# A change to a kernel

A Trainium2 kernel in Tile for eight cores. Each change is traced through the code before it is run; then its result is given, and at the end why.

## The inputs

From the reference program:

~~~python
kernel_name = 'mk_adj_preln_d1_adj_r2_91aaea'
~~~

The reference program's inputs, by name, type and shape, before any split over the cores:

~~~text
x: bfloat16 [32, 256, 128]
adj: bfloat16 [32, 256, 256]
L0_gnn_w_se: bfloat16 [3, 128]
L0_gnn_b_se: bfloat16 [3]
L0_gnn_conv1_w: bfloat16 [128, 128, 1]
L0_gnn_bn1_g: bfloat16 [128]
L0_gnn_bn1_b: bfloat16 [128]
L0_gnn_bn1_m: bfloat16 [128]
L0_gnn_bn1_v: bfloat16 [128]
L0_gnn_conv2_w: bfloat16 [128, 128, 17]
L0_gnn_bn2_g: bfloat16 [128]
L0_gnn_bn2_b: bfloat16 [128]
L0_gnn_bn2_m: bfloat16 [128]
L0_gnn_bn2_v: bfloat16 [128]
L0_gnn_w_msg: bfloat16 [128, 128]
L0_gnn_b_msg: bfloat16 [128]
L0_gnn_w_ih: bfloat16 [384, 256]
L0_gnn_b_ih: bfloat16 [384]
L0_gnn_w_hh: bfloat16 [384, 128]
L0_gnn_b_hh: bfloat16 [384]
~~~

## The kernel

This version passes the check below.

~~~python
from concourse import mybir
from concourse.libnrt import logical_to_physical_core_id, PhysicalAddress
from concourse.replica_groups import get_dma_mask_from_physical
N_CORES = 8
BF = mybir.dt.bfloat16
F32 = mybir.dt.float32
ACT = mybir.ActivationFunctionType
ALU = mybir.AluOpType
EPS = 1e-5
NG = 4
PADW = 272
TAPS = 17
ZW = 32
W8 = ("core_a", "core_b", "hbm")
def input_shard_spec():
    return {"x": (W8, None, None), "adj": (W8, None, None)}
def kernel(tc, ins, outs):
    nc = tc.nc
    out = outs[0]
    x, adj = ins["x"], ins["adj"]
    PE, A, V, G, S = nc.tensor, nc.scalar, nc.vector, nc.gpsimd, nc.sync
    def inp(name):
        return ins["L0_gnn_" + name]
    def col(ap, t=None):
        if t is None:
            return ap[:].rearrange("(p o) -> p o", o=1)
        return ap[:].rearrange("(t p) -> p t", p=128)
    with (
        tc.sbuf_pool(name="const", bufs=1) as const,
        tc.psum_pool(name="psum", bufs=8) as psum,
        tc.manual_schedule(),
    ):
        def sb(shape, name, dt=BF):
            return const.tile(shape, dt, name=name)
        def bank(shape, dt=F32):
            return psum.tile(shape, dt, name="bank", tag="bank")
        ident = sb([128, 128], "ident")
        e0 = sb([128, 128], "e0")
        warm = sb([128, 512], "warm")
        x_nat = sb([128, NG, 2, 128], "x_nat")
        adj_nat = sb([128, NG, 2, 256], "adj_nat")
        w2n = sb([128, 128, TAPS], "w2n")
        w2s = sb([128, 128, TAPS], "w2s")
        w2t = sb([128, TAPS, 128], "w2t")
        wc1 = sb([128, 128], "wc1")
        wmg = sb([128, 128], "wmg")
        wse = sb([3, 128], "wse")
        wc1t = sb([128, 128], "wc1t")
        wmgt = sb([128, 128], "wmgt")
        wset = sb([128, 2, 3], "wset")
        wih = sb([128, 3, 256], "wih")
        whh = sb([128, 3, 128], "whh")
        wiht = sb([128, 6, 128], "wiht")
        whht = sb([128, 3, 128], "whht")
        bn = [sb([128, 4], "bnp%d" % i) for i in range(2)]
        rsd = [sb([128, 1], "rsd%d" % i, F32) for i in range(2)]
        bsc = [sb([128, 1], "bsc%d" % i, F32) for i in range(2)]
        bsh = [sb([128, 1], "bsh%d" % i, F32) for i in range(2)]
        bih = sb([128, 3], "bih")
        bhh = sb([128, 3], "bhh")
        brz = sb([128, 2], "brz", F32)
        bhn = sb([128, 1], "bhn", F32)
        bnn = sb([128, 1], "bnn", F32)
        bms = sb([128, 131], "bms")
        junk = sb([1, 8], "junk", F32)
        eps = sb([128, 1], "eps", F32)
        h0 = sb([128, NG, PADW], "h0")
        h1 = sb([128, NG, PADW], "h1")
        hn = sb([128, NG, 2, 128], "hn")
        Z = sb([128, 2, (NG + 1) * ZW], "Z")
        sp = sb([128, 2, NG, 3], "sp", F32)
        sq = sb([128, 2, NG], "sq", F32)
        ab = sb([128, 2, 256], "ab")
        recv = sb([128, N_CORES, NG, 256], "recv")
        ob = sb([128, NG, 2, 128], "ob")
        def xh(g0):
            return x[g0:g0 + 2].rearrange("g (p c) d -> p g c d", c=2)
        def ah(g0):
            return adj[g0:g0 + 2].rearrange("g (p c) m -> p g c m", c=2)
        w2d = inp("conv2_w")
        S.dma_start(x_nat[:, 0:2], xh(0))
        A.dma_start(wc1[:], inp("conv1_w")[:].rearrange("o i k -> o (i k)"))
        S.dma_start(w2n[:, 0:64], w2d[:, 0:64])
        A.dma_start(bn[1][:, 0:1], col(inp("bn2_v")))
        S.dma_start(bn[1][:, 1:2], col(inp("bn2_g")))
        A.dma_start(w2n[:, 64:128], w2d[:, 64:128])
        S.dma_start(x_nat[:, 2:4], xh(2))
        S.dma_start(wmg[:], inp("w_msg")[:])
        S.dma_start(wse[:], inp("w_se")[:])
        S.dma_start(adj_nat[:, 0:2], ah(0))
        S.dma_start(adj_nat[:, 2:4], ah(2))
        S.dma_start(wih[:], inp("w_ih")[:].rearrange("(t p) i -> p t i", p=128))
        S.dma_start(whh[:], inp("w_hh")[:].rearrange("(t p) i -> p t i", p=128))
        V.memset(warm[:], 0.0)
        V.memset(junk[:], 0.0)
        V.memset(eps[:], EPS)
        V.memset(ident[:], 1.0)
        V.memset(e0[:], 0.0)
        V.memset(e0[0:1, :], 1.0)
        V.memset(bms[:], 0.0)
        for t in (h0, h1):
            V.memset(t[:, :, 0:8], 0.0)
            V.memset(t[:, :, 264:272], 0.0)
        V.memset(Z[:], 0.0)
        zv = Z[:].rearrange("p c (g k) -> p c g k", k=ZW)[:, :, 0:NG]
        V.memset(zv[:, :, :, 18:20], -1.0)
        A.activation(junk[:], junk[:], ACT.Sqrt)
        for k, nm in enumerate("vgmb"):
            G.dma_start(bn[0][:, k:k + 1], col(inp("bn1_" + nm)))
        G.affine_select(
            out=ident[:], in_=ident[:], pattern=[[-1, 128]], compare_op=ALU.is_equal,
            fill=0.0, base=0, channel_multiplier=1,
        )
        wps = bank([128, 512])
        for _ in range(15):
            PE.matmul(wps[:], warm[:, 0:128], warm[:], start=True, stop=True)
        def ln_stats(hf):
            st = sb([128, 4, 6], "st%d" % hf, F32)
            mv = sb([128, 4, 2], "mv%d" % hf, F32)
            xs = x_nat[:, 2 * hf:2 * hf + 2].rearrange("p g c d -> p (g c) d")
            for k in range(4):
                V.bn_stats(st[:, k], xs[:, k])
            for k in range(4):
                V.bn_aggr(mv[:, k], st[:, k])
            return mv
        def ln_rstd(hf, mv):
            rs = sb([128, 4], "rs%d" % hf, F32)
            sd = sb([128, 4], "sd%d" % hf, F32)
            A.activation(sd[:], mv[:, :, 1], ACT.Sqrt, bias=eps[:])
            V.reciprocal(rs[:], sd[:])
            return rs
        def ln_norm(hf, mv, rs, k):
            V.tensor_scalar(hn[:, 2 * hf + k // 2, k % 2], x_nat[:, 2 * hf + k // 2, k % 2],
                            mv[:, k, 0:1], rs[:, k:k + 1], ALU.subtract, ALU.mult)
        def bn_rstd(i):
            sd = sb([128, 1], "bsd%d" % i, F32)
            A.activation(sd[:], bn[i][:, 0:1], ACT.Sqrt, bias=eps[:])
            V.reciprocal(rsd[i][:], sd[:])
        def bn_scale(i):
            V.tensor_tensor(bsc[i][:], rsd[i][:], bn[i][:, 1:2], ALU.mult)
        def bn_shift(i):
            tmp = sb([128, 1], "bnt%d" % i, F32)
            V.tensor_tensor(tmp[:], bsc[i][:], bn[i][:, 2:3], ALU.mult)
            V.tensor_tensor(bsh[i][:], bn[i][:, 3:4], tmp[:], ALU.subtract)
        def h_tr(ps, g):
            for c in range(2):
                PE.transpose(ps[:, g % 2, c], hn[:, g, c], ident[:])
        def h_relu(ps, g):
            A.activation(h0[:, g, 8:264].rearrange("d (p c) -> d c p", c=2), ps[:, g % 2], ACT.Relu)
        mv0 = ln_stats(0)
        bn_rstd(1)
        rs0 = ln_rstd(0, mv0)
        G.dma_start(bms[0:1, 128:131], inp("b_se")[:].rearrange("(o d) -> o d", o=1))
        G.dma_start(bms[0:1, 0:128], inp("b_msg")[:].rearrange("(o d) -> o d", o=1))
        bn_scale(1)
        for k in range(4):
            ln_norm(0, mv0, rs0, k)
        V.tensor_scalar(w2s[:, 0:64], w2n[:, 0:64], bsc[1][:], None, ALU.mult)
        V.tensor_scalar(w2s[:, 64:128], w2n[:, 64:128], bsc[1][:], None, ALU.mult)
        wt = bank([128, 4, 128], BF)
        PE.transpose(wt[:, 0], wc1[:], ident[:])
        V.tensor_copy(wc1t[:], wt[:, 0])
        hps = bank([128, 2, 2, 128], BF)
        h_tr(hps, 0)
        h_relu(hps, 0)
        h_tr(hps, 1)
        h_relu(hps, 1)
        bn_rstd(0)
        for k, nm in ((2, "m"), (3, "b")):
            G.dma_start(bn[1][:, k:k + 1], col(inp("bn2_" + nm)))
        bn_scale(0)
        bn_shift(0)
        def conv1(hf):
            ps = bank([128, 2, 256])
            PE.matmul(ps[:], wc1t[:], h0[:, 2 * hf:2 * hf + 2, 8:264], start=True, stop=True)
            A.activation(h1[:, 2 * hf:2 * hf + 2, 8:264], ps[:], ACT.Relu, bias=bsh[0][:], scale=bsc[0][:])
        def w2_tr(k0, k1):
            ps = bank([128, 8, 128], BF)
            for k in range(k0, k1):
                PE.transpose(ps[:, k - k0], w2s[:, :, k], ident[:])
            return ps[:, 0:k1 - k0]
        pa = w2_tr(0, 6)
        V.tensor_copy(w2t[:, 0:6], pa)
        conv1(0)
        pb = w2_tr(6, 12)
        V.tensor_copy(w2t[:, 6:12], pb)
        pc = w2_tr(12, 17)
        A.copy(w2t[:, 12:17], pc)
        mv1 = ln_stats(1)
        rs1 = ln_rstd(1, mv1)
        A.activation(junk[:], junk[:], ACT.Tanh)
        G.dma_start(bih[:], col(inp("b_ih"), 3))
        G.dma_start(bhh[:], col(inp("b_hh"), 3))
        for k in range(4):
            ln_norm(1, mv1, rs1, k)
        PE.transpose(wt[:, 1], wmg[:], ident[:])
        PE.transpose(wt[:, 2, 0:4][:, 0:3], wse[:], ident[0:3, 0:3])
        A.copy(wmgt[:], wt[:, 1])
        for j in range(2):
            A.copy(wset[:, j], wt[:, 2, 0:3])
        def mask_tr(hf):
            mk = bank([128, 2, 2, 2, 128], BF)
            for g in range(2):
                a = adj_nat[:, 2 * hf + g].rearrange("p c (q k) -> p c k q", k=2)
                for mc in range(2):
                    for c in range(2):
                        PE.transpose(mk[:, g, mc, c], a[:, c, mc], ident[:])
            return mk
        def chunk(t, g, c, pad=8):
            return t[:, g, pad:pad + 256].rearrange("d (p c) -> d c p", c=2)[:, c]
        def conv2_mm(ps, gs, taps):
            for k in taps:
                if k < 0:
                    PE.matmul(ps, ident[:], h0[:, gs, 8:264], start=True, stop=False)
                else:
                    PE.matmul(ps, w2t[:, k], h1[:, gs, k:k + 256], start=False, stop=k == TAPS - 1)
        mk = [None, None]
        msg = [sb([128, 2, 2, 128], "msg%d" % i) for i in range(2)]
        def msg_mm(hf):
            ps = bank([128, 2, 2, 128])
            for g in range(2):
                for c in range(2):
                    PE.matmul(ps[:, g, c], chunk(h0, 2 * hf + g, c), wmgt[:], start=g + c == 0, stop=False)
            PE.matmul(ps[:].rearrange("p g c d -> p (g c) d"), e0[:],
                      bms[:, 0:128].unsqueeze(1).to_broadcast([128, 4, 128]), start=False, stop=True)
            A.activation(msg[hf][:], ps[:], ACT.Relu)
        c2a = bank([128, 2, 256])
        conv2_mm(c2a[:], slice(0, 2), range(-1, 7))
        mk[0] = mask_tr(0)
        hps = bank([128, 2, 2, 128], BF)
        h_tr(hps, 2)
        h_relu(hps, 2)
        h_tr(hps, 3)
        h_relu(hps, 3)
        conv2_mm(c2a[:], slice(0, 2), range(7, 14))
        conv1(1)
        sps = bank([128, 2, NG, 2, 3])
        for c in range(2):
            for g in range(NG):
                PE.matmul(sps[:, c, g], chunk(h0, g, c), wset[:], start=g + c == 0, stop=False)
        PE.matmul(sps[:].rearrange("p c g s r -> p (c g s) r"), e0[:],
                  bms[:, 128:131].unsqueeze(1).to_broadcast([128, 16, 3]), start=False, stop=True)
        conv2_mm(c2a[:], slice(0, 2), range(14, 17))
        s6 = sps[:].rearrange("p c g s r -> p c g (s r)")
        V.tensor_copy(zv[:, :, :, 3:9], s6)
        A.activation(sp[:], s6[:, :, :, 0:3], ACT.Square, scale=0.5 ** 0.5)
        V.tensor_tensor(zv[:, :, :, 0:3], s6[:, :, :, 0:3], zv[:, :, :, 3:6], ALU.subtract)
        V.tensor_reduce(sq[:], sp[:], mybir.AxisListType.X, ALU.add)
        V.tensor_tensor(zv[:, :, :, 9:12], s6[:, :, :, 0:3], zv[:, :, :, 3:6], ALU.subtract)
        V.tensor_copy(zv[:, :, :, 15], sq[:])
        V.tensor_copy(zv[:, :, :, 21], sq[:])
        V.tensor_tensor(zv[:, :, :, 16], sq[:], zv[:, :, :, 15], ALU.subtract)
        V.tensor_tensor(zv[:, :, :, 22], sq[:], zv[:, :, :, 15], ALU.subtract)
        bn_shift(1)
        xc = sb([128, NG, 256], "xc")
        A.activation(xc[:, 0:2], c2a[:], ACT.Relu, bias=bsh[1][:])
        msg_mm(0)
        mk[1] = mask_tr(1)
        zp = bank([128, 2, 2, 128], BF)
        for w in range(2):
            for c in range(2):
                PE.transpose(zp[:, w, c], Z[:, c, 3 * w:3 * w + 128], ident[:])
        V.tensor_copy(ab[:], zp[:].rearrange("k w c p -> k w (c p)"))
        msg_mm(1)
        G.tensor_scalar(whh[:, 2], whh[:, 2], 0.5, None, ALU.mult)
        G.tensor_tensor(brz[:], bih[:, 0:2], bhh[:, 0:2], ALU.add)
        G.tensor_scalar(brz[:], brz[:], 0.5, None, ALU.mult)
        G.tensor_scalar(bhn[:], bhh[:, 2:3], 0.5, None, ALU.mult)
        G.tensor_tensor(bnn[:], bih[:, 2:3], bhn[:], ALU.add)
        ps = bank([128, 8, 128], BF)
        for t in range(3):
            for b in range(2):
                PE.transpose(ps[:, 2 * t + b], wih[:, t, b * 128:b * 128 + 128], ident[:])
        V.tensor_copy(wiht[:], ps[:, 0:6])
        ps = bank([128, 8, 128], BF)
        for t in range(3):
            PE.transpose(ps[:, t], whh[:, t], ident[:])
        V.tensor_copy(whht[:], ps[:, 0:3])
        ex = sb([128, NG, 2, 256], "ex")
        am = sb([128, NG, 2, 256], "am")
        xn = sb([128, NG, 256], "xn")
        def dist(g):
            ps = bank([128, 2, 256])
            r = slice(32 * g, 32 * g + 32)
            for mc in range(2):
                PE.matmul(ps[:, mc], ab[r, 0, mc * 128:mc * 128 + 128], ab[r, 1],
                          start=True, stop=True)
            A.activation(ex[:, g], ps[:], ACT.Exp, scale=2.0)
            V.tensor_tensor(am[:, g], ex[:, g], mk[g // 2][:, g % 2].rearrange("m a c p -> m a (c p)"), ALU.mult)
        def nmp(hf):
            ps = bank([128, 2, 256])
            for g in range(2):
                for mc in range(2):
                    PE.matmul(ps[:, g], msg[hf][:, g, mc], am[:, 2 * hf + g, mc],
                              start=mc == 0, stop=mc == 1)
            V.tensor_copy(xn[:, 2 * hf:2 * hf + 2].rearrange("d g (p c) -> d g c p", c=2),
                          ps[:].rearrange("d g (c p) -> d g c p", c=2))
        def gru_pre(gs):
            n = gs.stop - gs.start
            hh = h0[:, gs, 8:264]
            p = [bank([128, n, 256]) for _ in range(4)]
            PE.matmul(p[3][:], whht[:, 2], hh, start=True, stop=True)
            for t in range(2):
                PE.matmul(p[t][:], whht[:, t], hh, start=True, stop=False)
                PE.matmul(p[t][:], wiht[:, 2 * t + 1], xn[:, gs], start=False, stop=False)
            PE.matmul(p[2][:], whht[:, 2], hh, start=True, stop=False)
            PE.matmul(p[2][:], wiht[:, 5], xn[:, gs], start=False, stop=False)
            return p
        def gru_main(gs, p, nm):
            n = gs.stop - gs.start
            hh = h0[:, gs, 8:264]
            rp, zp, np_, p2 = p
            def t_(name):
                return sb([128, n, 256], name + nm)
            PE.matmul(rp[:], wiht[:, 0], xc[:, gs], start=False, stop=True)
            tr = t_("tr")
            A.activation(tr[:], rp[:], ACT.Tanh, bias=brz[:, 0:1], scale=0.5)
            PE.matmul(np_[:], wiht[:, 4], xc[:, gs], start=False, stop=False)
            PE.matmul(zp[:], wiht[:, 2], xc[:, gs], start=False, stop=True)
            q = t_("q")
            V.scalar_tensor_tensor(q[:], p2[:], bhn[:], tr[:], ALU.add, ALU.mult)
            tz = t_("tz")
            A.activation(tz[:], zp[:], ACT.Tanh, bias=brz[:, 1:2], scale=0.5)
            return rp, tz, np_, q
        def gru_mid(gs, np_, q, nm):
            n = gs.stop - gs.start
            PE.matmul(np_[:], ident[:], q[:], start=False, stop=True)
            nn = sb([128, n, 256], "nn" + nm)
            A.activation(nn[:], np_[:], ACT.Tanh, bias=bnn[:])
            return nn
        def gru_post(gs, tz, nn, nm):
            n = gs.stop - gs.start
            hh = h0[:, gs, 8:264]
            zc = sb([128, n, 256], "zc" + nm)
            V.tensor_scalar(zc[:], tz[:], 0.5, 0.5, ALU.mult, ALU.add)
            d = sb([128, n, 256], "d" + nm)
            V.tensor_tensor(d[:], hh, nn[:], ALU.subtract)
            e = sb([128, n, 256], "e" + nm)
            V.tensor_tensor(e[:], zc[:], d[:], ALU.mult)
            f = sb([128, n, 256], "f" + nm)
            V.tensor_tensor(f[:], nn[:], e[:], ALU.add)
            return f
        def gru_out(gs, f):
            n = gs.stop - gs.start
            po = bank([128, n, 2, 128], BF)
            for g in range(n):
                for c in range(2):
                    PE.transpose(po[:, g, c], chunk(f, g, c, 0), ident[:])
            V.tensor_tensor(ob[:, gs], po[:], x_nat[:, gs], ALU.add)
        P0, P2, P3 = slice(0, 2), slice(2, 3), slice(3, 4)
        for g in range(2):
            dist(g)
        c2b = bank([128, 1, 256])
        conv2_mm(c2b[:], P2, range(-1, 9))
        nmp(0)
        conv2_mm(c2b[:], P2, range(9, 17))
        A.activation(xc[:, P2], c2b[:], ACT.Relu, bias=bsh[1][:])
        with tc.collective(replica_groups=[list(range(N_CORES))], shared_outs=[recv[:]], sems=3) as cc:
            def exchange(i, gs):
                n = gs.stop - gs.start
                for arm in tc.SwitchCoreId([mybir.EngineType.Pool, mybir.EngineType.SP]):
                    rank = arm.logical % N_CORES
                    base = arm.logical - rank
                    def phys(r):
                        return logical_to_physical_core_id(base + r, arm.node_id_4)
                    def mask(r):
                        return get_dma_mask_from_physical(phys(r), phys(0))
                    rv = recv[:].rearrange("p r g k -> p g r k")
                    if rank:
                        to = PhysicalAddress.from_phys(phys(0), node_id=arm.node_id_4)
                        assert to.rid == arm.pa.rid
                        cc.remote_dma(
                            recv[:, rank, gs], ob[:, gs].rearrange("p g c d -> p g (c d)"),
                            remote_sem=cc.sems[i],
                            pid=to.pnc, routing_id=to.rid, dma_engine_mask=mask(rank),
                        )
                    else:
                        total = sum(bin(mask(r)).count("1") for r in range(1, N_CORES))
                        o = out[:].rearrange("(r g) (p c) d -> g p r (c d)", g=NG, c=2)
                        for g in range(gs.start, gs.stop):
                            nc.sync.dma_start(o[g][:, 0], ob[:, g].rearrange("p c d -> p (c d)"))
                        cc.wait_entry_barrier(synchronizes=[recv[:, :, gs]])
                        cc.wait_inc(cc.sems[i], total, acquire=[recv[:, :, gs]])
                        for g in range(gs.start, gs.stop):
                            nc.sync.dma_start(o[g][:, 1:], recv[:, 1:, g])
            p = gru_pre(P0)
            _, tz, np_, q = gru_main(P0, p, "a")
            for g in range(2, 4):
                dist(g)
            nn = gru_mid(P0, np_, q, "a")
            f = gru_post(P0, tz, nn, "a")
            c2c = bank([128, 1, 256])
            conv2_mm(c2c[:], P3, range(-1, 8))
            gru_out(P0, f)
            nmp(1)
            exchange(0, P0)
            p = gru_pre(P2)
            _, tz, np_, q = gru_main(P2, p, "b")
            conv2_mm(c2c[:], P3, range(8, 14))
            nn = gru_mid(P2, np_, q, "b")
            f = gru_post(P2, tz, nn, "b")
            conv2_mm(c2c[:], P3, range(14, 17))
            A.activation(xc[:, P3], c2c[:], ACT.Relu, bias=bsh[1][:])
            gru_out(P2, f)
            exchange(1, P2)
            p = gru_pre(P3)
            _, tz, np_, q = gru_main(P3, p, "c")
            nn = gru_mid(P3, np_, q, "c")
            f = gru_post(P3, tz, nn, "c")
            gru_out(P3, f)
            exchange(2, P3)
~~~

## The check

Each version is built for the chip and then run in the instruction-level simulator with its race detector on. The run must end, and the outputs must be finite and agree with the reference within bounds. A version can fail by a data race, a semaphore race, a deadlock, NaN or inf, wrong values, a read of memory that it has not written, or a refusal by the build. The simulator fills memory that was never written with NaN and refuses most reads of bytes that still belong to an earlier tile. Tile gives a tile its slot at its first write; tiles of one tag take their slots in the order in which the code first writes them, while other ready work may be reordered; a deadlock over slots is found when the kernel is built. The race detector takes semaphore waits and drains, with what follows from them, as order. Queue order serves between TensorE's matmuls and transposes, except in the row-tile case below; on another engine it does not order a compute instruction's write after an earlier compute instruction's read, whatever the distance. It also counts as data races, when nothing orders them, two engines on one PSUM bank and 32-partition quadrant, reads included; two matmuls from different row tiles of one tiling mode into one bank and quadrant; and two Pool instructions in which different Q7 cores both read or both write the same 16 partitions, the cores being counted from each operand's start partition. A wait on an engine's compute instruction covers its earlier compute instructions. Most reads of SBUF or PSUM bytes last written under another tensor's name are refused, padding included.

## Change 1, to the kernel above

~~~diff
--- before.py
+++ after.py
@@ -36,11 +36,10 @@
             return psum.tile(shape, dt, name="bank", tag="bank")
         ident = sb([128, 128], "ident")
         e0 = sb([128, 128], "e0")
-        warm = sb([128, 512], "warm")
+        warm = sb([128, 128], "warm")
         x_nat = sb([128, NG, 2, 128], "x_nat")
         adj_nat = sb([128, NG, 2, 256], "adj_nat")
         w2n = sb([128, 128, TAPS], "w2n")
-        w2s = sb([128, 128, TAPS], "w2s")
         w2t = sb([128, TAPS, 128], "w2t")
         wc1 = sb([128, 128], "wc1")
         wmg = sb([128, 128], "wmg")
@@ -77,13 +76,10 @@
             return x[g0:g0 + 2].rearrange("g (p c) d -> p g c d", c=2)
         def ah(g0):
             return adj[g0:g0 + 2].rearrange("g (p c) m -> p g c m", c=2)
-        w2d = inp("conv2_w")
         S.dma_start(x_nat[:, 0:2], xh(0))
-        A.dma_start(wc1[:], inp("conv1_w")[:].rearrange("o i k -> o (i k)"))
-        S.dma_start(w2n[:, 0:64], w2d[:, 0:64])
-        A.dma_start(bn[1][:, 0:1], col(inp("bn2_v")))
-        S.dma_start(bn[1][:, 1:2], col(inp("bn2_g")))
-        A.dma_start(w2n[:, 64:128], w2d[:, 64:128])
+        A.activation(junk[:], junk[:], ACT.Sqrt)
+        A.dma_start(w2n[:], inp("conv2_w")[:])
+        S.dma_start(wc1[:], inp("conv1_w")[:].rearrange("o i k -> o (i k)"))
         S.dma_start(x_nat[:, 2:4], xh(2))
         S.dma_start(wmg[:], inp("w_msg")[:])
         S.dma_start(wse[:], inp("w_se")[:])
@@ -92,7 +88,6 @@
         S.dma_start(wih[:], inp("w_ih")[:].rearrange("(t p) i -> p t i", p=128))
         S.dma_start(whh[:], inp("w_hh")[:].rearrange("(t p) i -> p t i", p=128))
         V.memset(warm[:], 0.0)
-        V.memset(junk[:], 0.0)
         V.memset(eps[:], EPS)
         V.memset(ident[:], 1.0)
         V.memset(e0[:], 0.0)
@@ -101,120 +96,127 @@
         for t in (h0, h1):
             V.memset(t[:, :, 0:8], 0.0)
             V.memset(t[:, :, 264:272], 0.0)
+        zv = Z[:].rearrange("p c (g k) -> p c g k", k=ZW)[:, :, 0:NG]
         V.memset(Z[:], 0.0)
-        zv = Z[:].rearrange("p c (g k) -> p c g k", k=ZW)[:, :, 0:NG]
         V.memset(zv[:, :, :, 18:20], -1.0)
-        A.activation(junk[:], junk[:], ACT.Sqrt)
+        G.memset(junk[:], 0.0)
         for k, nm in enumerate("vgmb"):
             G.dma_start(bn[0][:, k:k + 1], col(inp("bn1_" + nm)))
         G.affine_select(
             out=ident[:], in_=ident[:], pattern=[[-1, 128]], compare_op=ALU.is_equal,
             fill=0.0, base=0, channel_multiplier=1,
         )
+        G.dma_start(bms[0:1, 128:131], inp("b_se")[:].rearrange("(o d) -> o d", o=1))
+        G.dma_start(bms[0:1, 0:128], inp("b_msg")[:].rearrange("(o d) -> o d", o=1))
+        for k, nm in enumerate("vgmb"):
+            G.dma_start(bn[1][:, k:k + 1], col(inp("bn2_" + nm)))
+        G.dma_start(bih[:], col(inp("b_ih"), 3))
+        G.dma_start(bhh[:], col(inp("b_hh"), 3))
         wps = bank([128, 512])
-        for _ in range(15):
-            PE.matmul(wps[:], warm[:, 0:128], warm[:], start=True, stop=True)
+        wr = warm[:].unsqueeze(1).to_broadcast([128, 4, 128])
+        for _ in range(9):
+            PE.matmul(wps[:].rearrange("p (a b) -> p a b", a=4), warm[:], wr, start=True, stop=True)
+        st = [sb([128, 4, 6], "st%d" % i, F32) for i in range(2)]
+        mv = [sb([128, 4, 2], "mv%d" % i, F32) for i in range(2)]
+        sd = [sb([128, 4], "sd%d" % i, F32) for i in range(2)]
+        rs = [sb([128, 4], "rs%d" % i, F32) for i in range(2)]
         def ln_stats(hf):
-            st = sb([128, 4, 6], "st%d" % hf, F32)
-            mv = sb([128, 4, 2], "mv%d" % hf, F32)
             xs = x_nat[:, 2 * hf:2 * hf + 2].rearrange("p g c d -> p (g c) d")
             for k in range(4):
-                V.bn_stats(st[:, k], xs[:, k])
+                V.bn_stats(st[hf][:, k], xs[:, k])
             for k in range(4):
-                V.bn_aggr(mv[:, k], st[:, k])
-            return mv
-        def ln_rstd(hf, mv):
-            rs = sb([128, 4], "rs%d" % hf, F32)
-            sd = sb([128, 4], "sd%d" % hf, F32)
-            A.activation(sd[:], mv[:, :, 1], ACT.Sqrt, bias=eps[:])
-            V.reciprocal(rs[:], sd[:])
-            return rs
-        def ln_norm(hf, mv, rs, k):
-            V.tensor_scalar(hn[:, 2 * hf + k // 2, k % 2], x_nat[:, 2 * hf + k // 2, k % 2],
-                            mv[:, k, 0:1], rs[:, k:k + 1], ALU.subtract, ALU.mult)
-        def bn_rstd(i):
-            sd = sb([128, 1], "bsd%d" % i, F32)
-            A.activation(sd[:], bn[i][:, 0:1], ACT.Sqrt, bias=eps[:])
-            V.reciprocal(rsd[i][:], sd[:])
+                V.bn_aggr(mv[hf][:, k], st[hf][:, k])
+        def ln_rstd(hf):
+            A.activation(sd[hf][:], mv[hf][:, :, 1], ACT.Sqrt, bias=eps[:])
+            V.reciprocal(rs[hf][:], sd[hf][:])
+        def ln_norm(g):
+            hf, k = g // 2, 2 * (g % 2)
+            for c in range(2):
+                V.tensor_scalar(hn[:, g, c], x_nat[:, g, c], mv[hf][:, k + c, 0:1],
+                                rs[hf][:, k + c:k + c + 1], ALU.subtract, ALU.mult)
+        bsd = [sb([128, 1], "bsd%d" % i, F32) for i in range(2)]
+        def bn_sqrt(i):
+            A.activation(bsd[i][:], bn[i][:, 0:1], ACT.Sqrt, bias=eps[:])
         def bn_scale(i):
+            V.reciprocal(rsd[i][:], bsd[i][:])
             V.tensor_tensor(bsc[i][:], rsd[i][:], bn[i][:, 1:2], ALU.mult)
         def bn_shift(i):
             tmp = sb([128, 1], "bnt%d" % i, F32)
             V.tensor_tensor(tmp[:], bsc[i][:], bn[i][:, 2:3], ALU.mult)
             V.tensor_tensor(bsh[i][:], bn[i][:, 3:4], tmp[:], ALU.subtract)
-        def h_tr(ps, g):
+        hps = [None] * NG
+        def h_tr(g):
+            if g % 2 == 0:
+                hps[g] = hps[g + 1] = bank([128, 2, 2, 128], BF)
             for c in range(2):
-                PE.transpose(ps[:, g % 2, c], hn[:, g, c], ident[:])
-        def h_relu(ps, g):
-            A.activation(h0[:, g, 8:264].rearrange("d (p c) -> d c p", c=2), ps[:, g % 2], ACT.Relu)
-        mv0 = ln_stats(0)
-        bn_rstd(1)
-        rs0 = ln_rstd(0, mv0)
-        G.dma_start(bms[0:1, 128:131], inp("b_se")[:].rearrange("(o d) -> o d", o=1))
-        G.dma_start(bms[0:1, 0:128], inp("b_msg")[:].rearrange("(o d) -> o d", o=1))
-        bn_scale(1)
-        for k in range(4):
-            ln_norm(0, mv0, rs0, k)
-        V.tensor_scalar(w2s[:, 0:64], w2n[:, 0:64], bsc[1][:], None, ALU.mult)
-        V.tensor_scalar(w2s[:, 64:128], w2n[:, 64:128], bsc[1][:], None, ALU.mult)
+                PE.transpose(hps[g][:, g % 2, c], hn[:, g, c], ident[:])
+        def h_relu(g):
+            A.activation(h0[:, g, 8:264].rearrange("d (p c) -> d c p", c=2), hps[g][:, g % 2], ACT.Relu)
+        def conv1(g):
+            ps = bank([128, 256])
+            PE.matmul(ps[:], wc1t[:], h0[:, g, 8:264], start=True, stop=True)
+            A.activation(h1[:, g, 8:264], ps[:], ACT.Relu, bias=bsh[0][:], scale=bsc[0][:])
+        def w2_tr(k0, k1):
+            ps = bank([128, 8, 128], BF)
+            for k in range(k0, k1):
+                PE.transpose(ps[:, k - k0], w2n[:, :, k], ident[:])
+            return ps[:, 0:k1 - k0]
+        ln_stats(0)
+        ln_rstd(0)
+        ln_norm(0)
+        ln_norm(1)
+        bn_sqrt(0)
+        bn_scale(0)
         wt = bank([128, 4, 128], BF)
         PE.transpose(wt[:, 0], wc1[:], ident[:])
         V.tensor_copy(wc1t[:], wt[:, 0])
-        hps = bank([128, 2, 2, 128], BF)
-        h_tr(hps, 0)
-        h_relu(hps, 0)
-        h_tr(hps, 1)
-        h_relu(hps, 1)
-        bn_rstd(0)
-        for k, nm in ((2, "m"), (3, "b")):
-            G.dma_start(bn[1][:, k:k + 1], col(inp("bn2_" + nm)))
-        bn_scale(0)
         bn_shift(0)
-        def conv1(hf):
-            ps = bank([128, 2, 256])
-            PE.matmul(ps[:], wc1t[:], h0[:, 2 * hf:2 * hf + 2, 8:264], start=True, stop=True)
-            A.activation(h1[:, 2 * hf:2 * hf + 2, 8:264], ps[:], ACT.Relu, bias=bsh[0][:], scale=bsc[0][:])
-        def w2_tr(k0, k1):
-            ps = bank([128, 8, 128], BF)
-            for k in range(k0, k1):
-                PE.transpose(ps[:, k - k0], w2s[:, :, k], ident[:])
-            return ps[:, 0:k1 - k0]
+        h_tr(0)
+        h_relu(0)
         pa = w2_tr(0, 6)
         V.tensor_copy(w2t[:, 0:6], pa)
+        h_tr(1)
+        h_relu(1)
         conv1(0)
         pb = w2_tr(6, 12)
         V.tensor_copy(w2t[:, 6:12], pb)
+        conv1(1)
         pc = w2_tr(12, 17)
         A.copy(w2t[:, 12:17], pc)
-        mv1 = ln_stats(1)
-        rs1 = ln_rstd(1, mv1)
-        A.activation(junk[:], junk[:], ACT.Tanh)
-        G.dma_start(bih[:], col(inp("b_ih"), 3))
-        G.dma_start(bhh[:], col(inp("b_hh"), 3))
-        for k in range(4):
-            ln_norm(1, mv1, rs1, k)
         PE.transpose(wt[:, 1], wmg[:], ident[:])
         PE.transpose(wt[:, 2, 0:4][:, 0:3], wse[:], ident[0:3, 0:3])
         A.copy(wmgt[:], wt[:, 1])
         for j in range(2):
             A.copy(wset[:, j], wt[:, 2, 0:3])
-        def mask_tr(hf):
-            mk = bank([128, 2, 2, 2, 128], BF)
-            for g in range(2):
-                a = adj_nat[:, 2 * hf + g].rearrange("p c (q k) -> p c k q", k=2)
-                for mc in range(2):
-                    for c in range(2):
-                        PE.transpose(mk[:, g, mc, c], a[:, c, mc], ident[:])
-            return mk
+        bn_sqrt(1)
+        ln_stats(1)
+        ln_rstd(1)
+        A.activation(junk[:], junk[:], ACT.Tanh)
+        bn_scale(1)
+        ln_norm(2)
+        ln_norm(3)
+        bn_shift(1)
+        mk = [None] * NG
+        def mask_tr(g):
+            if g % 2 == 0:
+                mk[g] = mk[g + 1] = bank([128, 2, 2, 2, 128], BF)
+            a = adj_nat[:, g].rearrange("p c (q k) -> p c k q", k=2)
+            for mc in range(2):
+                for c in range(2):
+                    PE.transpose(mk[g][:, g % 2, mc, c], a[:, c, mc], ident[:])
         def chunk(t, g, c, pad=8):
             return t[:, g, pad:pad + 256].rearrange("d (p c) -> d c p", c=2)[:, c]
-        def conv2_mm(ps, gs, taps):
-            for k in taps:
-                if k < 0:
-                    PE.matmul(ps, ident[:], h0[:, gs, 8:264], start=True, stop=False)
-                else:
-                    PE.matmul(ps, w2t[:, k], h1[:, gs, k:k + 256], start=False, stop=k == TAPS - 1)
-        mk = [None, None]
+        c2 = [None] * NG
+        def conv2(g, k0, k1):
+            if k0 == 0:
+                c2[g] = bank([128, 256])
+            for k in range(k0, k1):
+                PE.matmul(c2[g][:], w2t[:, k], h1[:, g, k:k + 256], start=k == 0, stop=k == TAPS - 1)
+        xt = sb([128, NG, 256], "xt")
+        xc = sb([128, NG, 256], "xc")
+        def conv2_out(g):
+            V.scalar_tensor_tensor(xt[:, g], c2[g][:], bsc[1][:], h0[:, g, 8:264], ALU.mult, ALU.add)
+            V.tensor_scalar(xc[:, g], xt[:, g], bsh[1][:], 0.0, ALU.add, ALU.max)
         msg = [sb([128, 2, 2, 128], "msg%d" % i) for i in range(2)]
         def msg_mm(hf):
             ps = bank([128, 2, 2, 128])
@@ -224,49 +226,50 @@
             PE.matmul(ps[:].rearrange("p g c d -> p (g c) d"), e0[:],
                       bms[:, 0:128].unsqueeze(1).to_broadcast([128, 4, 128]), start=False, stop=True)
             A.activation(msg[hf][:], ps[:], ACT.Relu)
-        c2a = bank([128, 2, 256])
-        conv2_mm(c2a[:], slice(0, 2), range(-1, 7))
-        mk[0] = mask_tr(0)
-        hps = bank([128, 2, 2, 128], BF)
-        h_tr(hps, 2)
-        h_relu(hps, 2)
-        h_tr(hps, 3)
-        h_relu(hps, 3)
-        conv2_mm(c2a[:], slice(0, 2), range(7, 14))
-        conv1(1)
+        conv2(0, 0, 17)
+        h_tr(2)
+        h_relu(2)
+        mask_tr(0)
+        h_tr(3)
+        h_relu(3)
+        conv2_out(0)
+        mask_tr(1)
+        conv2(1, 0, 6)
+        conv1(2)
+        conv1(3)
+        conv2(1, 6, 10)
         sps = bank([128, 2, NG, 2, 3])
         for c in range(2):
             for g in range(NG):
                 PE.matmul(sps[:, c, g], chunk(h0, g, c), wset[:], start=g + c == 0, stop=False)
         PE.matmul(sps[:].rearrange("p c g s r -> p (c g s) r"), e0[:],
                   bms[:, 128:131].unsqueeze(1).to_broadcast([128, 16, 3]), start=False, stop=True)
-        conv2_mm(c2a[:], slice(0, 2), range(14, 17))
+        conv2(1, 10, 17)
         s6 = sps[:].rearrange("p c g s r -> p c g (s r)")
         V.tensor_copy(zv[:, :, :, 3:9], s6)
         A.activation(sp[:], s6[:, :, :, 0:3], ACT.Square, scale=0.5 ** 0.5)
         V.tensor_tensor(zv[:, :, :, 0:3], s6[:, :, :, 0:3], zv[:, :, :, 3:6], ALU.subtract)
+        V.tensor_tensor(zv[:, :, :, 9:12], s6[:, :, :, 0:3], zv[:, :, :, 3:6], ALU.subtract)
         V.tensor_reduce(sq[:], sp[:], mybir.AxisListType.X, ALU.add)
-        V.tensor_tensor(zv[:, :, :, 9:12], s6[:, :, :, 0:3], zv[:, :, :, 3:6], ALU.subtract)
         V.tensor_copy(zv[:, :, :, 15], sq[:])
         V.tensor_copy(zv[:, :, :, 21], sq[:])
         V.tensor_tensor(zv[:, :, :, 16], sq[:], zv[:, :, :, 15], ALU.subtract)
         V.tensor_tensor(zv[:, :, :, 22], sq[:], zv[:, :, :, 15], ALU.subtract)
-        bn_shift(1)
-        xc = sb([128, NG, 256], "xc")
-        A.activation(xc[:, 0:2], c2a[:], ACT.Relu, bias=bsh[1][:])
+        conv2_out(1)
         msg_mm(0)
-        mk[1] = mask_tr(1)
+        mask_tr(2)
         zp = bank([128, 2, 2, 128], BF)
         for w in range(2):
             for c in range(2):
                 PE.transpose(zp[:, w, c], Z[:, c, 3 * w:3 * w + 128], ident[:])
         V.tensor_copy(ab[:], zp[:].rearrange("k w c p -> k w (c p)"))
+        mask_tr(3)
         msg_mm(1)
         G.tensor_scalar(whh[:, 2], whh[:, 2], 0.5, None, ALU.mult)
         G.tensor_tensor(brz[:], bih[:, 0:2], bhh[:, 0:2], ALU.add)
         G.tensor_scalar(brz[:], brz[:], 0.5, None, ALU.mult)
         G.tensor_scalar(bhn[:], bhh[:, 2:3], 0.5, None, ALU.mult)
-        G.tensor_tensor(bnn[:], bih[:, 2:3], bhn[:], ALU.add)
+        G.tensor_copy(bnn[:], bih[:, 2:3])
         ps = bank([128, 8, 128], BF)
         for t in range(3):
             for b in range(2):
@@ -286,78 +289,83 @@
                 PE.matmul(ps[:, mc], ab[r, 0, mc * 128:mc * 128 + 128], ab[r, 1],
                           start=True, stop=True)
             A.activation(ex[:, g], ps[:], ACT.Exp, scale=2.0)
-            V.tensor_tensor(am[:, g], ex[:, g], mk[g // 2][:, g % 2].rearrange("m a c p -> m a (c p)"), ALU.mult)
-        def nmp(hf):
-            ps = bank([128, 2, 256])
-            for g in range(2):
-                for mc in range(2):
-                    PE.matmul(ps[:, g], msg[hf][:, g, mc], am[:, 2 * hf + g, mc],
-                              start=mc == 0, stop=mc == 1)
-            V.tensor_copy(xn[:, 2 * hf:2 * hf + 2].rearrange("d g (p c) -> d g c p", c=2),
-                          ps[:].rearrange("d g (c p) -> d g c p", c=2))
-        def gru_pre(gs):
-            n = gs.stop - gs.start
-            hh = h0[:, gs, 8:264]
-            p = [bank([128, n, 256]) for _ in range(4)]
-            PE.matmul(p[3][:], whht[:, 2], hh, start=True, stop=True)
-            for t in range(2):
-                PE.matmul(p[t][:], whht[:, t], hh, start=True, stop=False)
-                PE.matmul(p[t][:], wiht[:, 2 * t + 1], xn[:, gs], start=False, stop=False)
-            PE.matmul(p[2][:], whht[:, 2], hh, start=True, stop=False)
-            PE.matmul(p[2][:], wiht[:, 5], xn[:, gs], start=False, stop=False)
-            return p
-        def gru_main(gs, p, nm):
-            n = gs.stop - gs.start
-            hh = h0[:, gs, 8:264]
-            rp, zp, np_, p2 = p
-            def t_(name):
-                return sb([128, n, 256], name + nm)
-            PE.matmul(rp[:], wiht[:, 0], xc[:, gs], start=False, stop=True)
-            tr = t_("tr")
-            A.activation(tr[:], rp[:], ACT.Tanh, bias=brz[:, 0:1], scale=0.5)
-            PE.matmul(np_[:], wiht[:, 4], xc[:, gs], start=False, stop=False)
-            PE.matmul(zp[:], wiht[:, 2], xc[:, gs], start=False, stop=True)
-            q = t_("q")
-            V.scalar_tensor_tensor(q[:], p2[:], bhn[:], tr[:], ALU.add, ALU.mult)
-            tz = t_("tz")
-            A.activation(tz[:], zp[:], ACT.Tanh, bias=brz[:, 1:2], scale=0.5)
-            return rp, tz, np_, q
-        def gru_mid(gs, np_, q, nm):
-            n = gs.stop - gs.start
-            PE.matmul(np_[:], ident[:], q[:], start=False, stop=True)
-            nn = sb([128, n, 256], "nn" + nm)
-            A.activation(nn[:], np_[:], ACT.Tanh, bias=bnn[:])
-            return nn
-        def gru_post(gs, tz, nn, nm):
-            n = gs.stop - gs.start
-            hh = h0[:, gs, 8:264]
-            zc = sb([128, n, 256], "zc" + nm)
-            V.tensor_scalar(zc[:], tz[:], 0.5, 0.5, ALU.mult, ALU.add)
-            d = sb([128, n, 256], "d" + nm)
-            V.tensor_tensor(d[:], hh, nn[:], ALU.subtract)
-            e = sb([128, n, 256], "e" + nm)
-            V.tensor_tensor(e[:], zc[:], d[:], ALU.mult)
-            f = sb([128, n, 256], "f" + nm)
-            V.tensor_tensor(f[:], nn[:], e[:], ALU.add)
-            return f
-        def gru_out(gs, f):
-            n = gs.stop - gs.start
-            po = bank([128, n, 2, 128], BF)
-            for g in range(n):
-                for c in range(2):
-                    PE.transpose(po[:, g, c], chunk(f, g, c, 0), ident[:])
-            V.tensor_tensor(ob[:, gs], po[:], x_nat[:, gs], ALU.add)
-        P0, P2, P3 = slice(0, 2), slice(2, 3), slice(3, 4)
-        for g in range(2):
+            V.tensor_tensor(am[:, g], ex[:, g], mk[g][:, g % 2].rearrange("m a c p -> m a (c p)"), ALU.mult)
+        def nmp(g):
+            ps = bank([128, 256])
+            for mc in range(2):
+                PE.matmul(ps[:], msg[g // 2][:, g % 2, mc], am[:, g, mc], start=mc == 0, stop=mc == 1)
+            A.copy(xn[:, g].rearrange("d (p c) -> d c p", c=2), ps[:].rearrange("d (c p) -> d c p", c=2))
+        class Gru:
+            def __init__(self, gs, nm):
+                self.gs, self.nm, self.n = gs, nm, gs.stop - gs.start
+                self.hh = h0[:, gs, 8:264]
+            def t(self, name):
+                return sb([128, self.n, 256], name + self.nm)
+            def hidden(self):
+                ps = bank([128, self.n, 256])
+                PE.matmul(ps[:], whht[:, 2], self.hh, start=True, stop=True)
+                self.gh = self.t("gh")
+                A.activation(self.gh[:], ps[:], ACT.Identity, bias=bhn[:])
+            def pre(self, gates):
+                self.p = getattr(self, "p", {})
+                for t in gates:
+                    ps = self.p[t] = bank([128, self.n, 256])
+                    if t < 2:
+                        PE.matmul(ps[:], whht[:, t], self.hh, start=True, stop=False)
+                    PE.matmul(ps[:], wiht[:, 2 * t + 1], xn[:, self.gs], start=t == 2, stop=False)
+            def main(self, add_on_pe):
+                p = self.p
+                self.pe = add_on_pe
+                PE.matmul(p[0][:], wiht[:, 0], xc[:, self.gs], start=False, stop=True)
+                tr = self.t("tr")
+                A.activation(tr[:], p[0][:], ACT.Tanh, bias=brz[:, 0:1], scale=0.5)
+                PE.matmul(p[2][:], wiht[:, 4], xc[:, self.gs], start=False, stop=not add_on_pe)
+                PE.matmul(p[1][:], wiht[:, 2], xc[:, self.gs], start=False, stop=True)
+                self.q = self.t("q")
+                V.scalar_tensor_tensor(self.q[:], tr[:], 1.0, self.gh[:], ALU.add, ALU.mult)
+                self.tz = self.t("tz")
+                A.activation(self.tz[:], p[1][:], ACT.Tanh, bias=brz[:, 1:2], scale=0.5)
+            def mid(self):
+                if self.pe:
+                    PE.matmul(self.p[2][:], ident[:], self.q[:], start=False, stop=True)
+                    arg = self.p[2]
+                else:
+                    arg = self.t("a")
+                    V.tensor_tensor(arg[:], self.p[2][:], self.q[:], ALU.add)
+                self.nn = self.t("nn")
+                A.activation(self.nn[:], arg[:], ACT.Tanh, bias=bnn[:])
+            def post(self):
+                zc, d, e, f = (self.t(k) for k in ("zc", "d", "e", "f"))
+                V.tensor_scalar(zc[:], self.tz[:], 0.5, 0.5, ALU.mult, ALU.add)
+                V.tensor_tensor(d[:], self.hh, self.nn[:], ALU.subtract)
+                V.tensor_tensor(e[:], zc[:], d[:], ALU.mult)
+                V.tensor_tensor(f[:], self.nn[:], e[:], ALU.add)
+                self.f = f
+            def out(self):
+                po = bank([128, self.n, 2, 128], BF)
+                for g in range(self.n):
+                    for c in range(2):
+                        PE.transpose(po[:, g, c], chunk(self.f, g, c, 0), ident[:])
+                V.tensor_tensor(ob[:, self.gs], po[:], x_nat[:, self.gs], ALU.add)
+        for g in range(4):
             dist(g)
-        c2b = bank([128, 1, 256])
-        conv2_mm(c2b[:], P2, range(-1, 9))
+        conv2(2, 0, 10)
         nmp(0)
-        conv2_mm(c2b[:], P2, range(9, 17))
-        A.activation(xc[:, P2], c2b[:], ACT.Relu, bias=bsh[1][:])
-        with tc.collective(replica_groups=[list(range(N_CORES))], shared_outs=[recv[:]], sems=3) as cc:
+        nmp(1)
+        conv2(2, 10, 17)
+        conv2_out(2)
+        nmp(2)
+        nmp(3)
+        P = [slice(0, 2), slice(2, 3), slice(3, 4)]
+        ga, gb, gc = (Gru(P[i], "abc"[i]) for i in range(3))
+        ga.hidden()
+        ga.pre((0, 2, 1))
+        ga.main(False)
+        with tc.collective(replica_groups=[list(range(N_CORES))], shared_outs=[recv[:]], sems=5) as cc:
+            sems = list(cc.sems)
             def exchange(i, gs):
-                n = gs.stop - gs.start
+                groups = [(1, 8)] if i < 2 else [(1, 4), (4, 6), (6, 8)]
+                ss = [sems.pop(0) for _ in groups]
                 for arm in tc.SwitchCoreId([mybir.EngineType.Pool, mybir.EngineType.SP]):
                     rank = arm.logical % N_CORES
                     base = arm.logical - rank
@@ -365,47 +373,44 @@
                         return logical_to_physical_core_id(base + r, arm.node_id_4)
                     def mask(r):
                         return get_dma_mask_from_physical(phys(r), phys(0))
-                    rv = recv[:].rearrange("p r g k -> p g r k")
                     if rank:
                         to = PhysicalAddress.from_phys(phys(0), node_id=arm.node_id_4)
                         assert to.rid == arm.pa.rid
+                        sem = next(s for s, (a, b) in zip(ss, groups) if a <= rank < b)
                         cc.remote_dma(
                             recv[:, rank, gs], ob[:, gs].rearrange("p g c d -> p g (c d)"),
-                            remote_sem=cc.sems[i],
+                            remote_sem=sem,
                             pid=to.pnc, routing_id=to.rid, dma_engine_mask=mask(rank),
                         )
                     else:
-                        total = sum(bin(mask(r)).count("1") for r in range(1, N_CORES))
                         o = out[:].rearrange("(r g) (p c) d -> g p r (c d)", g=NG, c=2)
                         for g in range(gs.start, gs.stop):
                             nc.sync.dma_start(o[g][:, 0], ob[:, g].rearrange("p c d -> p (c d)"))
                         cc.wait_entry_barrier(synchronizes=[recv[:, :, gs]])
-                        cc.wait_inc(cc.sems[i], total, acquire=[recv[:, :, gs]])
-                        for g in range(gs.start, gs.stop):
-                            nc.sync.dma_start(o[g][:, 1:], recv[:, 1:, g])
-            p = gru_pre(P0)
-            _, tz, np_, q = gru_main(P0, p, "a")
-            for g in range(2, 4):
-                dist(g)
-            nn = gru_mid(P0, np_, q, "a")
-            f = gru_post(P0, tz, nn, "a")
-            c2c = bank([128, 1, 256])
-            conv2_mm(c2c[:], P3, range(-1, 8))
-            gru_out(P0, f)
-            nmp(1)
-            exchange(0, P0)
-            p = gru_pre(P2)
-            _, tz, np_, q = gru_main(P2, p, "b")
-            conv2_mm(c2c[:], P3, range(8, 14))
-            nn = gru_mid(P2, np_, q, "b")
-            f = gru_post(P2, tz, nn, "b")
-            conv2_mm(c2c[:], P3, range(14, 17))
-            A.activation(xc[:, P3], c2c[:], ACT.Relu, bias=bsh[1][:])
-            gru_out(P2, f)
-            exchange(1, P2)
-            p = gru_pre(P3)
-            _, tz, np_, q = gru_main(P3, p, "c")
-            nn = gru_mid(P3, np_, q, "c")
-            f = gru_post(P3, tz, nn, "c")
-            gru_out(P3, f)
-            exchange(2, P3)
+                        for s, (a, b) in zip(ss, groups):
+                            total = sum(bin(mask(r)).count("1") for r in range(a, b))
+                            cc.wait_inc(s, total, acquire=[recv[:, a:b, gs]])
+                        for a, b in groups:
+                            for g in range(gs.start, gs.stop):
+                                nc.sync.dma_start(o[g][:, a:b], recv[:, a:b, g])
+            conv2(3, 0, 9)
+            ga.mid()
+            gb.hidden()
+            gb.pre((0, 2, 1))
+            gb.main(True)
+            ga.post()
+            conv2(3, 9, 17)
+            gb.mid()
+            ga.out()
+            exchange(0, P[0])
+            conv2_out(3)
+            gc.hidden()
+            gc.pre((0, 2, 1))
+            gb.post()
+            gc.main(True)
+            gb.out()
+            exchange(1, P[1])
+            gc.mid()
+            gc.post()
+            gc.out()
+            exchange(2, P[2])
~~~

### Trace

1. The diff, in order.
 - `warm` shrinks to [128, 128]; `w2s` goes.
 - Loads: `w2n` in one A DMA, `wc1` on S, all of `bn[1]` on G. `A.activation(junk[:], junk[:], ACT.Sqrt)` moves up to just before the A DMA.
 - `V.memset(junk[:], 0.0)` goes; `G.memset(junk[:], 0.0)` is added after the Z memsets. `zv` moves one line up. `bms`, `bih`, `bhh` DMAs move up.
 - Warm-up: nine matmuls with a broadcast moving operand into `wps`.
 - Layer norm and batch norm helpers are rewritten; `conv1`, `conv2`, `mask_tr`, `nmp` go per graph. BN2's scale leaves the weights and enters `conv2_out` with tiles `xt` and `xc`.
 - GRU becomes class `Gru` with new tiles `gh`, `a`; `bnn` becomes a copy of `bih[:, 2:3]`.
 - Collective: `sems=5`, three rank groups in the last exchange.

2. Warm-up operand. `wr` is [128, 4, 128] with step 0 in the second dim, 512 columns; `wps` viewed as [128, 4, 128] is 2048 bytes, one bank. The memset of `warm` covers all 128 columns. It closes there.

3. BN2 algebra. Before: weights times `bsc[1]`, identity added, bias `bsh[1]`. Now `V.scalar_tensor_tensor(xt[:, g], c2[g][:], bsc[1][:], h0..., ALU.mult, ALU.add)` gives c2*scale + h0, then `ALU.add` of `bsh[1]` and max with 0. The values match. One tensor input is in PSUM and one in SBUF, which keeps within the Trainium skill's PSUM page, where VectorE takes at most one tensor input from PSUM. `bsc[1]` and `bsh[1]` are written by `bn_scale(1)` and `bn_shift(1)`, both traced before `conv2_out(0)`. Their columns 0 to 3 of `bn[1]` come from the four G DMAs. Closed.

4. GRU algebra. `whh[:, 2]` and `bhn` carry 0.5, so `gh` = 0.5(Wh + b); `q` = (tr + 1)·gh, with r = (tr + 1)/2, gives r(Wh + b). The third gate bank now starts with `start=t == 2` on the `xn` matmul, followed by the `xc` matmul, and then either the identity matmul or the vector add. `bnn` = b_in. The former form held 0.5·b_hn in `bnn` and 0.5·Wh in the bank, so both forms agree. For `ga`, `stop=not add_on_pe` ends the group at the `xc` matmul and V adds `q`.

5. Are more than eight banks live at once in program order? Early: `wps` is finished, `wt` lives until `wset`, and `hps[0]`, `pa`, conv1(0), `pb`, conv1(1), `pc` follow; that is eight tiles in all, each with its last reader near. Middle: `c2[1]`, `hps[2]`, `mk[0]`, two conv1 banks, `sps`, then `msg`, `mk[2]`, `zp`; conv1 banks end with their own A read before `sps` opens, and `hps` ends before `c2[1]` opens. At `dist`, only two masks and the dist bank remain. Late: `ga` holds p[2] through `mid`, with `c2[3]` open; `gb.hidden` and `gb.pre` come after `ga.mid`, adding four. `c2[3]`, `gb.p[2]` and the output bank are then three. No slot wait depends on a later line. Closed.

6. Mask tiles. `mk[g] = mk[g + 1]` is set at even g; `mask_tr(1)` writes half `g % 2` = 1 of the same bank. All four masks are traced before `dist`. Closed.

7. Semaphores. `sems.pop(0)` runs outside the arm loop: exchange 0 takes one, exchange 1 one, exchange 2 three, five in total. In the last, ranks 1-3, 4-5, 6-7 go to their own semaphore, and `total` sums `mask(r)` over the same range a..b. Each rank increments one semaphore once. `recv[:, a:b, g]` is read after the waits that acquire it. Closed.

8. Space. `w2s` frees 128·17·2 = 4352 bytes per partition and `warm` frees 768; `xt` adds 2048, `gh` over three instances 2048, `a` 1024. The sum does not grow.

9. Z. `zv` is an access pattern built before the memset; building a view reads nothing, and `V.memset(Z[:], 0.0)` still precedes the -1.0 write.

10. `junk`. Which line writes it before its first read? Its users in order are now:
 - `A.activation(junk[:], junk[:], ACT.Sqrt)`, after the first S DMA;
 - `G.memset(junk[:], 0.0)`, after the Z memsets;
 - `A.activation(junk[:], junk[:], ACT.Tanh)`, much later.
 `junk` is a [1, 8] F32 tile of its own, 32 bytes on partition 0. No DMA or other line names it. The old order had `V.memset(junk[:], 0.0)` ahead of the Sqrt; that line is removed.

11. Could the Pool memset still run first? Tile derives dependencies from the order of the traced accesses. Traced after the activation, the memset is a write after the activation's read and write, so it is made to wait for the activation, not the reverse. The slot is also given at the first write, which is the activation's own output. So on every schedule the Sqrt takes its eight elements from bytes that nothing has written, and the simulator holds NaN there.

12. Does the value matter? The activation serves to bring in the Sqrt table; its result is overwritten by the memset and never reaches an output. That does not help, since the read itself is the offence under the check: this unwritten read is refused. A NaN report on the way would be a second label for the same line.

13. Weighing. Algebra, banks, semaphores and space all close. The read of `junk` in step 10 is certain, near the start of the ACT queue, and independent of timing. The forecast is a failure as a read of memory never written, at the first Sqrt activation.

Verdict before the run: it reads memory that it has not written, or goes out of bounds (chance of passing: 4 in 100).

### Result

The version read memory that it had not written, or went out of bounds.

~~~text
concourse.bass_interp.WorkerFailure: Worker process crashed during simulation: 1 (exit code 1), 2 (exit code 1), 3 (exit code 1), 4 (exit code 1), 5 (exit code 1), 6 (exit code 1), 7 (exit code 1), 8 (exit code 1)
Worker 1 raised RuntimeError: Attempt to read data for sbuf tensor junk_133 (id: 37) accessed memory that's uninitialized
(The other workers' errors are in this exception's `raised`, and on stderr.)
~~~

## Trying a fix

Steps 10 and 11 found this fault. The message's `junk_133` is the [1, 8] tile `junk`: its first access is the Sqrt activation, which the change placed ahead of `G.memset(junk[:], 0.0)`. The repair traces that Pool memset first and keeps the early Sqrt.

~~~diff
--- before.py
+++ after.py
@@ -78,4 +78,5 @@
             return adj[g0:g0 + 2].rearrange("g (p c) m -> p g c m", c=2)
         S.dma_start(x_nat[:, 0:2], xh(0))
+        G.memset(junk[:], 0.0)
         A.activation(junk[:], junk[:], ACT.Sqrt)
         A.dma_start(w2n[:], inp("conv2_w")[:])
@@ -100,5 +101,4 @@
         V.memset(Z[:], 0.0)
         V.memset(zv[:, :, :, 18:20], -1.0)
-        G.memset(junk[:], 0.0)
         for k, nm in enumerate("vgmb"):
             G.dma_start(bn[0][:, k:k + 1], col(inp("bn1_" + nm)))
~~~

The memset now writes all eight elements before the Sqrt reads them, and Tile makes the activation wait for Pool. The memset depends on nothing, so no cycle arises; tiles and space stay the same. The first fault stopped the run early, so later parts are untried: the per-graph banks, the unfolded BN2 scale and the five semaphores. Recounted, they close, which leaves a modest risk. Chance of passing: 88 in 100.

The patched version passed the check.

The run confirms that the early Sqrt works once `G.memset(junk[:], 0.0)` stands above it, and that no fault hidden behind the first one remains in the simulator; the patched version was not run on a chip. The patch cures the fault. It keeps the memset on Pool and the early place of the Sqrt, which now waits for another engine's write, as it did in the passing kernel. `junk` has no other unwritten read to mend.

## Why change 1 failed

The deciding rule is the check's: most reads, this activation's included, need an earlier write of the same bytes in the code. Before the change, `V.memset(junk[:], 0.0)` stood above the Sqrt and supplied it. By the code, only the checker objects: `junk` feeds nothing but itself, and no output depends on it. A chip was not run.

The trace in hindsight. Steps 10 and 11 decided it, and both runs bear them out.

Step 5 is false at "`c2[3]`, `gb.p[2]` and the output bank are then three": `gb.mid()` stands before `ga.out()`, so `gb.p[2]` has had its last read in the code, and two remain.

Step 7 is false at "Each rank increments one semaphore once": `total` sums `bin(mask(r)).count("1")`, so each send is counted as its mask's bits, and rank 0 sends nothing.

The patched version, unchanged in those parts, bears out that banks, sums and semaphores pass in the simulator.

To carry over. When a read is moved earlier, as with a table-warming activation, or the memset that fills its input is moved, check that a write of every byte it reads still stands above it in the code, even if the result is never used; a memset placed below becomes a later overwrite, even on an idle engine.
